# Attention loop of a fused adaLN block: causal masking moved into the score matmuls, query rotation moved from VectorE to GpSimd, and projections split around the second query transpose

A Trainium2 kernel in raw Bass, reviewed for correctness before it was run.

## The reference

~~~python
import numpy as np
import jax
import jax.numpy as jnp
def _softmax(x, axis=-1):
    return jax.nn.softmax(x, axis=axis)
def _gelu(x):
    return jax.nn.gelu(x, approximate=True)
def _silu(x):
    return jax.nn.silu(x)
def _sigmoid(x):
    return jax.nn.sigmoid(x)
def _layernorm(x, axis=-1, eps=1e-05):
    m = jnp.mean(x, axis=axis, keepdims=True)
    v = jnp.var(x, axis=axis, keepdims=True)
    return (x - m) / jnp.sqrt(v + eps)
def _scatter_add(tgt, idx, src, axis=0):
    return tgt.at[idx].add(src)
def _segment_sum(src, seg, n):
    return jax.ops.segment_sum(src, seg, n)
kernel_name = 'mk_adaln_d1_jaxref_r8_8ffec9'
def setup_inputs(seed: int=0):
    np.random.seed(seed)
    _w = jnp.asarray
    def _L0_attn_setup():
        import jax, jax.numpy as jnp
        import numpy as np
        B, S, HID = (1, 256, 256)
        H, KVH, HD = (32, 8, 64)
        THETA = 10000.0
        def _rotate_half(x):
            x1, x2 = jnp.split(x, 2, axis=-1)
            return jnp.concatenate([-x2, x1], axis=-1)
        def _rope_cos_sin(seq_len, head_dim, theta, dtype):
            inv_freq = 1.0 / theta ** (jnp.arange(0, head_dim, 2, dtype=jnp.float32) / head_dim)
            pos = jnp.arange(seq_len, dtype=jnp.float32)
            freqs = pos[:, None] * inv_freq[None, :]
            emb = jnp.concatenate([freqs, freqs], axis=-1)
            return (jnp.cos(emb).astype(dtype), jnp.sin(emb).astype(dtype))
        key = jax.random.key(seed)
        k0, k1, k2, k3, k4 = jax.random.split(key, 5)
        w = lambda k, shape: jax.random.normal(k, shape, dtype=jnp.float32) * 0.02
        return {'hidden_states': jax.random.normal(k0, (B, S, HID), dtype=jnp.float32), 'Wq': w(k1, (H * HD, HID)), 'Wk': w(k2, (KVH * HD, HID)), 'Wv': w(k3, (KVH * HD, HID)), 'Wo': w(k4, (HID, H * HD))}
    _L0_attn_in = _L0_attn_setup()
    def _L0_ffn_setup():
        import jax, jax.numpy as jnp
        import numpy as np
        TOP_K = 2
        LORA_SCALE = 32.0 / 16.0
        key = jax.random.key(seed)
        ks = jax.random.split(key, 11)
        B, S, D, F, E, R = (4, 128, 256, 704, 8, 16)
        sd, sf = (1.0 / np.sqrt(D), 1.0 / np.sqrt(F))
        return {'x': jax.random.normal(ks[0], (B, S, D), jnp.float32), 'gate_w': jax.random.normal(ks[1], (E, D), jnp.float32) * 0.02, 'w1': jax.random.normal(ks[2], (F, D), jnp.float32) * sd, 'w3': jax.random.normal(ks[3], (F, D), jnp.float32) * sd, 'w2': jax.random.normal(ks[4], (D, F), jnp.float32) * sf, 'a1': jax.random.normal(ks[5], (E, R, D), jnp.float32) * sd, 'b1': jax.random.normal(ks[6], (E, F, R), jnp.float32) * 0.01, 'a3': jax.random.normal(ks[7], (E, R, D), jnp.float32) * sd, 'b3': jax.random.normal(ks[8], (E, F, R), jnp.float32) * 0.01, 'a2': jax.random.normal(ks[9], (E, R, F), jnp.float32) * sf, 'b2': jax.random.normal(ks[10], (E, D, R), jnp.float32) * 0.01}
    _L0_ffn_in = _L0_ffn_setup()
    _L0_c = _w((lambda *s: np.random.randn(*s).astype(np.float32) * 0.05)(2, 256))
    _L0_wmod = _w((lambda *s: np.random.randn(*s).astype(np.float32) * 0.05)(256, 6 * 256) * 256 ** (-0.5))
    _d = {'L0_attn_hidden_states': _L0_attn_in['hidden_states'], 'L0_attn_Wq': _L0_attn_in['Wq'], 'L0_attn_Wk': _L0_attn_in['Wk'], 'L0_attn_Wv': _L0_attn_in['Wv'], 'L0_attn_Wo': _L0_attn_in['Wo'], 'L0_ffn_gate_w': _L0_ffn_in['gate_w'], 'L0_ffn_w1': _L0_ffn_in['w1'], 'L0_ffn_w3': _L0_ffn_in['w3'], 'L0_ffn_w2': _L0_ffn_in['w2'], 'L0_ffn_a1': _L0_ffn_in['a1'], 'L0_ffn_b1': _L0_ffn_in['b1'], 'L0_ffn_a3': _L0_ffn_in['a3'], 'L0_ffn_b3': _L0_ffn_in['b3'], 'L0_ffn_a2': _L0_ffn_in['a2'], 'L0_ffn_b2': _L0_ffn_in['b2'], 'L0_c': _L0_c, 'L0_wmod': _L0_wmod}
    _x0 = _d['L0_attn_hidden_states']
    _d['L0_attn_hidden_states'] = jax.random.normal(jax.random.fold_in(jax.random.key(seed), 1), (2, 512, 256), dtype=_x0.dtype)
    del _x0
    return _d
def reference(L0_attn_hidden_states, L0_attn_Wq, L0_attn_Wk, L0_attn_Wv, L0_attn_Wo, L0_ffn_gate_w, L0_ffn_w1, L0_ffn_w3, L0_ffn_w2, L0_ffn_a1, L0_ffn_b1, L0_ffn_a3, L0_ffn_b3, L0_ffn_a2, L0_ffn_b2, L0_c, L0_wmod):
    def _L0_attn_ref(hidden_states, Wq, Wk, Wv, Wo):
        import jax, jax.numpy as jnp
        import numpy as np
        B, S, HID = (1, 256, 256)
        H, KVH, HD = (32, 8, 64)
        THETA = 10000.0
        def _rotate_half(x):
            x1, x2 = jnp.split(x, 2, axis=-1)
            return jnp.concatenate([-x2, x1], axis=-1)
        def _rope_cos_sin(seq_len, head_dim, theta, dtype):
            inv_freq = 1.0 / theta ** (jnp.arange(0, head_dim, 2, dtype=jnp.float32) / head_dim)
            pos = jnp.arange(seq_len, dtype=jnp.float32)
            freqs = pos[:, None] * inv_freq[None, :]
            emb = jnp.concatenate([freqs, freqs], axis=-1)
            return (jnp.cos(emb).astype(dtype), jnp.sin(emb).astype(dtype))
        b, s, _ = hidden_states.shape
        dtype = hidden_states.dtype
        q = (hidden_states @ Wq.T).reshape(b, s, H, HD).transpose(0, 2, 1, 3)
        k = (hidden_states @ Wk.T).reshape(b, s, KVH, HD).transpose(0, 2, 1, 3)
        v = (hidden_states @ Wv.T).reshape(b, s, KVH, HD).transpose(0, 2, 1, 3)
        cos, sin = _rope_cos_sin(s, HD, THETA, dtype)
        apply_rope = lambda x: x * cos + _rotate_half(x) * sin
        q = apply_rope(q)
        k = apply_rope(k)
        groups = H // KVH
        k = jnp.repeat(k, groups, axis=1)
        v = jnp.repeat(v, groups, axis=1)
        scale = 1.0 / jnp.sqrt(jnp.asarray(HD, dtype=dtype))
        logits = jnp.einsum('bhqd,bhkd->bhqk', q, k) * scale
        causal = jnp.tril(jnp.ones((s, s), dtype=bool))
        logits = jnp.where(causal, logits, jnp.finfo(dtype).min)
        attn = jax.nn.softmax(logits, axis=-1)
        out = jnp.einsum('bhqk,bhkd->bhqd', attn, v)
        out = out.transpose(0, 2, 1, 3).reshape(b, s, H * HD)
        return out @ Wo.T
    def _L0_ffn_ref(x, gate_w, w1, w3, w2, a1, b1, a3, b3, a2, b2):
        import jax, jax.numpy as jnp
        import numpy as np
        TOP_K = 2
        LORA_SCALE = 32.0 / 16.0
        B, S, D = x.shape
        E = gate_w.shape[0]
        xf = x.reshape(B * S, D)
        N = xf.shape[0]
        logits = xf @ gate_w.T
        top_w, top_i = jax.lax.top_k(logits, TOP_K)
        routing = jax.nn.softmax(top_w, axis=-1)
        w_full = jnp.zeros((N, E), x.dtype).at[jnp.arange(N)[:, None], top_i].add(routing)
        base1 = xf @ w1.T
        base3 = xf @ w3.T
        def expert_step(acc, p):
            A1, B1, A3, B3, A2, B2, we = p
            h1 = base1 + xf @ A1.T @ B1.T * LORA_SCALE
            h3 = base3 + xf @ A3.T @ B3.T * LORA_SCALE
            act = jax.nn.silu(h1) * h3
            out = act @ w2.T + act @ A2.T @ B2.T * LORA_SCALE
            return (acc + we[:, None] * out, None)
        init = jnp.zeros((N, D), x.dtype)
        out, _ = jax.lax.scan(expert_step, init, (a1, b1, a3, b3, a2, b2, w_full.T))
        return out.reshape(B, S, D)
    x = L0_attn_hidden_states
    mod = (_silu(L0_c) @ L0_wmod).reshape(L0_c.shape[0], 6, 1, -1)
    sa, ca, ga, sb, cb, gb = (mod[:, 0], mod[:, 1], mod[:, 2], mod[:, 3], mod[:, 4], mod[:, 5])
    ga = (2 * (ga >= 0) - 1) * jnp.maximum(jnp.abs(ga), 0.25)
    gb = (2 * (gb >= 0) - 1) * jnp.maximum(jnp.abs(gb), 0.25)
    h = _layernorm(x, axis=-1) * (1 + ca) + sa
    x = x + ga * _L0_attn_ref(h, L0_attn_Wq, L0_attn_Wk, L0_attn_Wv, L0_attn_Wo)
    h = _layernorm(x, axis=-1) * (1 + cb) + sb
    x = x + gb * _L0_ffn_ref(h, L0_ffn_gate_w, L0_ffn_w1, L0_ffn_w3, L0_ffn_w2, L0_ffn_a1, L0_ffn_b1, L0_ffn_a3, L0_ffn_b3, L0_ffn_a2, L0_ffn_b2)
    return x
_drawn_inputs = setup_inputs
def setup_inputs(seed=0):
    import zlib
    import numpy as np
    out = dict(_drawn_inputs(seed))
    spreads = {}
    factors = {'L0_attn_Wq': 8.0,
     'L0_attn_Wk': 8.0,
     'L0_attn_Wv': 6.683,
     'L0_attn_Wo': 6.551,
     'L0_ffn_gate_w': 4.434,
     'L0_ffn_a1': 6.479,
     'L0_ffn_b1': 6.477,
     'L0_ffn_a3': 6.693,
     'L0_ffn_b3': 6.772,
     'L0_ffn_a2': 6.681,
     'L0_ffn_b2': 6.727}
    for name, (base, spread) in spreads.items():
        noise = np.random.default_rng([zlib.crc32(name.encode()), seed]).standard_normal(out[name].shape)
        drawn = base * np.exp(spread * noise) if base else spread * noise
        out[name] = jnp.asarray(drawn.astype(out[name].dtype))
    for name, factor in factors.items():
        out[name] = (out[name] * factor).astype(out[name].dtype)
    return out
~~~

## The kernel before

This version passed the check below.

Parts that the change does not touch are left out, as marked.

~~~python
from contextlib import ExitStack
import numpy as np
import concourse.bass as bass
from concourse import mybir
F32 = mybir.dt.float32
F16 = mybir.dt.float16
F32R = mybir.dt.float32r
ALU = mybir.AluOpType
ACT = mybir.ActivationFunctionType
AX = mybir.AxisListType
P = 128
B, S, D = 2, 512, 256
H, KVH, HD = 32, 8, 64
F, E, R = 704, 8, 16
T = S // P
DK = D // P
G = H // KVH
GROUPS = B * KVH
HEADS = B * H
QKV = (G + 2) * HD
ROT = (G + 1) * HD
FT = -(-F // P)
EPS = 1e-5
SHIFT_UNIT = 64.0
SHIFT_BIAS = 4.0 * HD ** 0.5 / SHIFT_UNIT
MASKED = -1.0e30
KEY_OFF = [0, 512, 896, 1152]
PROBS = 1280
LORA_SCALE = 2.0
def wait(eng, sem, value):
    if isinstance(value, int) and value < 1:
        return
    eng.wait_ge(sem, value)
def wait_apart(eng, sem, value, passed):
    wait(eng, sem, value)
    eng.sem_inc(passed, 1)
def block_kernel(nc, x, wqkv, wo, cos, sin, cT, wmod, w1T, w3T, w2T, gateT, a1T, a3T, b1T, b3T, a2T, b2T, out):
    ctx = ExitStack()
    with ctx:
        def sb(name, shape, dt=F32):
            return ctx.enter_context(nc.sbuf_tensor(name, shape, dt))
        def sem(name):
            return ctx.enter_context(nc.semaphore(name))
        ps = ctx.enter_context(nc.psum_tensor("ps", [P, 8, 512], F32))
# ... lines 45 to 73 left out
        def at_sb(name, shape, dt=F32):
            return attention_buffers.enter_context(nc.sbuf_tensor(name, shape, dt))
# ... lines 76 to 86 left out
        kT = at_sb("kT", [P, 2, 2, S], F16)
        vh = at_sb("vh", [P, 2, T, HD + 1], F16)
        vl = at_sb("vl", [P, 2, T, HD], F16)
        prob = at_sb("prob", [P, 2, PROBS])
        ph = at_sb("ph", [P, 2, PROBS], F16)
        pl = at_sb("pl", [P, 2, PROBS], F16)
        mx = at_sb("mx", [P, 2, T])
        rsum = at_sb("rsum", [P, T])
        on = at_sb("on", [P, 2, T, 2 * HD])
        oT_h, oT_l = (at_sb(f"oT_{k}", [P, 2, 2, S], F32R) for k in "hl")
        junk = at_sb("junk", [P, PROBS], F16)
        ident16 = at_sb("ident16", [P, P], F16)
        causal = at_sb("causal", [P, S])
        attention_buffers.close()
        w13_h, w13_l = (sb(f"w13_{k}", [P, 2, DK, F], F32R) for k in "hl")
        b13_h, b13_l = (sb(f"b13_{k}", [P, 2, F], F32R) for k in "hl")
        a13_h, a13_l = (sb(f"a13_{k}", [P, 2, DK, P], F32R) for k in "hl")
        w2_sb = sb("w2_sb", [P, FT, D])
        xn_f = sb("xn_f", [P, B, T, D])
        wide = sb("wide", [P, 5, T, P])
        sil = sb("sil", [P, 2, S])
        tm_h, tm_l = (sb(f"tm_{k}", [P, B, 4, S], F32R) for k in "hl")
        gsum = sb("gsum", [P, FT, S])
        av = sb("av", [P, 2, S])
        uT = sb("uT", [P, 2, S])
# ... lines 112 to 135 left out
        mod_add = sem("mod_add")
        ln_stat, ln_aggr, ln_eps, ln_sqrt, ln_rec = (sem(f"ln_{k}") for k in ("stat", "aggr", "eps", "sqrt", "rec"))
        ln_n1, ln_n2, ln_rstd, xn_ready, xnT_mm, hT_ready = (
            sem(k) for k in ("ln_n1", "ln_n2", "ln_rstd", "xn_ready", "xnT_mm", "hT_ready"))
        g_s, g_a, g_m, g_wide, g_mm, g_ready = (sem(f"g_{k}") for k in ("s", "a", "m", "wide", "mm", "ready"))
        proj_done, rope_done, rotk_ready, rotq_ready = (
            sem(k) for k in ("proj_done", "rope_done", "rotk_ready", "rotq_ready"))
        kh_ready, kl_ready, qh_ready, ql_ready = (sem(k) for k in ("kh_ready", "kl_ready", "qh_ready", "ql_ready"))
        vh_ready, v_ready = sem("vh_ready"), sem("v_ready")
        tk_done, tk_evac, ta_done, ta_evac, tb_done, tb_evac = (
            sem(k) for k in ("tk_done", "tk_evac", "ta_done", "ta_evac", "tb_done", "tb_evac"))
        s1_done, maxed, m_ready = sem("s1_done"), sem("maxed"), sem("m_ready")
        st_done, exp_done, sel_done, ph_ready, pl_ready = (
            sem(k) for k in ("st_done", "exp_done", "sel_done", "ph_ready", "pl_ready"))
        pv_done, rsum_ready, normed = sem("pv_done"), sem("rsum_ready"), sem("normed")
        ot_done, ot_evac, ot_low_done, op_done, op_added = (
            sem(k) for k in ("ot_done", "ot_evac", "ot_low_done", "op_done", "op_added"))
        wqh_ready, wql_ready, woh_ready, wol_ready = (
            sem(k) for k in ("wqh_ready", "wql_ready", "woh_ready", "wol_ready"))
        hh_ready, hl_ready, ld_w2 = sem("hh_ready"), sem("hl_ready"), sem("ld_w2")
        acc_zero = sem("acc_zero")
        dve_passed, pool_passed = sem("dve_passed"), sem("pool_passed")
        r_mul, r_add = sem("r_mul"), sem("r_add")
        fs = {k: sem("f_" + k) for k in (
            "h2", "gate_mm", "lg", "v1", "eq", "rv", "fi", "oh1", "mk2", "v2", "eq2", "rv2", "fi2", "oh2",
            "dv", "ex", "den", "w1", "w2", "wide", "dwide", "mT_mm", "mT", "t_mm", "tm", "tmh", "tml", "tmd_l",
# ... lines 162 to 168 left out
        y1, y2 = tm[:, 0, :].rearrange("p (a d) -> p a d", a=2), tm[:, 1, :].rearrange("p (a d) -> p a d", a=2)
        def form(par, item, t, ab):
            return src[:, par, item, t, ab, :]
        @block.sync
        def _(sp):
# ... lines 174 to 180 left out
            sp.dma_start(wo_sb[:, :, :], wo[:, 0:2, :]).then_inc(ld_wo, 16)
            sp.wait_ge(proj_done, 7)
            for g in range(1, KVH):
                sp.wait_ge(wqh_ready, g)
                sp.wait_ge(wql_ready, g)
                sp.dma_start(wq_sb[:, :, :], wqkv[g]).then_inc(ld_w, 16)
                if g == 1:
# ... lines 188 to 208 left out
        def _(pe):
# ... lines 210 to 225 left out
                        mm = pe.transpose(ps[:, bank0 + k, t * P:(t + 1) * P], buf[:, t, k * P:(k + 1) * P], ident[:, :])
                    mm.then_inc(done, 1)
            transpose_rows(0, 0, xn, xnT_mm, 0)
            def project_first(b, t, bank):
                for k in range(DK):
                    mm = pe.matmul(ps[:, bank, 0:QKV], hT[:, b, k, t * P:(t + 1) * P], wq_sb[:, k, :],
                                   start=(k == 0), stop=(k == DK - 1))
                mm.then_inc(proj_done, 1)
            def mm3(o, lh, ll, rh, rl, first, last):
                pe.matmul(o, lh, rh, start=first, stop=False)
                pe.matmul(o, lh, rl, start=False, stop=False)
                return pe.matmul(o, ll, rh, start=False, stop=last)
            def project(g, w, b, t, bank):
                for k in range(DK):
                    mm = mm3(ps[:, bank, 0:QKV], hT_h[:, b, k, t * P:(t + 1) * P], hT_l[:, b, k, t * P:(t + 1) * P],
                             wq_h[:, w, k, :], wq_l[:, w, k, :], k == 0, k == DK - 1)
                mm.then_inc(proj_done, 1)
            def tk(g, par):
                pe.wait_ge(kh_ready, g + 1)
                pe.wait_ge(kl_ready, g + 1)
                for ab in range(2):
                    for t in range(T):
                        mm = pe.transpose(ps[:, T_BANK, ab * 256 + t * 64:ab * 256 + (t + 1) * 64].bitcast(F16),
                                          form(par, G, t, ab), ident16[:, :])
                mm.then_inc(tk_done, 1)
            def tq(par, item, ab, done):
                for t in range(T):
                    mm = pe.transpose(ps[:, T_BANK, t * 64:(t + 1) * 64].bitcast(F16), form(par, item, t, ab), ident16[:, :])
                mm.then_inc(done, 1)
            def ta(m, par, item):
                pe.wait_ge(qh_ready, m + 1)
                tq(par, item, 0, ta_done)
            def tb(m, par, item):
                pe.wait_ge(ql_ready, m + 1)
                pe.wait_ge(m_ready, m + 1)
                tq(par, item, 1, tb_done)
            def s1(m, mpar, kpar, f):
                bank = S1_BANK + (mpar + f) % 2
                wait(pe, maxed, 3 * m + f - 1)
                off = 0
                for qt in ([3], [2], [0, 1])[f]:
                    n = (qt + 1) * P
                    mm = pe.matmul(ps[:, bank, off:off + n], qT[:, mpar, 0, qt * P:(qt + 1) * P], kT[:, kpar, 0, 0:n],
                                   start=True, stop=True)
                    off += n
                mm.then_inc(s1_done, 1)
            def st(n, npar, kpar, f):
                bank = ST_BANK + (npar + f) % 2
                wait(pe, exp_done, 3 * n + f - 1)
                off = 0
                for kt in ([0], [1], [2, 3])[f]:
                    w = S - kt * P
                    for ab in range(2):
                        mm = pe.matmul(ps[:, bank, off:off + w], kT[:, kpar, ab, kt * P:(kt + 1) * P],
                                       qT[:, npar, ab, kt * P:S], start=(ab == 0), stop=(ab == 1))
                    off += w
                mm.then_inc(st_done, 1)
            def pv(n, npar, g, vpar):
                pe.wait_ge(ph_ready, n + 1)
                pe.wait_ge(pl_ready, n + 1)
                pe.wait_ge(v_ready, g + 1)
                wait(pe, normed, n)
                for qt in range(T):
                    at = qt * (HD + 1)
                    for kt in range(qt + 1):
                        c = KEY_OFF[kt] + (qt - kt) * P
                        first, last = kt == 0, kt == qt
                        pe.matmul(ps[:, PV_BANK, at:at + HD + 1], ph[:, npar, c:c + P], vh[:, vpar, kt, :],
# ... lines 294 to 304 left out
            def op(gg, g, w, par, t, bank):
                pe.wait_ge(ot_low_done, 2 * gg + 2)
                pe.wait_ge(wol_ready, g + 1)
                for p in range(2):
# ... lines 309 to 314 left out
            for t in range(T):
                if t == 0:
                    pe.wait_ge(hT_ready, 2)
                if t >= 2:
                    pe.wait_ge(rope_done, t - 1)
                project_first(0, t, MISC_BANK + t % 2)
                if t == 1:
# ... lines 322 to 326 left out
            for t in range(T - 1):
                pe.wait_ge(rope_done, t + 3)
                project_first(1, t, MISC_BANK + t % 2)
            tk(0, 0)
            pe.wait_ge(tk_evac, 1)
            ta(0, 0, 0)
            pe.wait_ge(ta_evac, 1)
            for f in range(3):
                s1(0, 0, 0, f)
# ... lines 336 to 341 left out
            mm.then_inc(g_mm, 1)
            pe.wait_ge(ta_evac, 2)
            tb(0, 0, 0)
            pe.wait_ge(g_ready, 2)
            pe.wait_ge(hl_ready, B)
            def group(g, b, odd, known=None):
# ... lines 348 to 351 left out
                for j in range(G):
# ... lines 353 to 357 left out
                    if more1:
                        pe.wait_ge(ta_evac, n + 2)
                        if j == 3:
                            pe.wait_ge(tk_evac, gg + 2)
# ... lines 362 to 369 left out
                    if j == 0 and before > 1:
                        if after > 0:
                            pe.wait_ge(rope_done, 4 * gg + 7)
                        op(gg - 2, g - 1, before_w, par, 1, M1)
                    if j == 1 and before > 1:
                        pe.wait_ge(op_added, 4 * gg - 6)
                        op(gg - 2, g - 1, before_w, par, 2, M1)
                    if j == 2 and before > 1:
                        if after > 0:
                            pe.wait_ge(rope_done, 4 * gg + (9 if after > 1 else 8))
                        else:
                            pe.wait_ge(ot_low_done, 2 * gg - 1)
                        op(gg - 2, g - 1, before_w, par, 3, M0)
                    g1, w1 = (g, w_now) if b == 1 else (g - 1, before_w)
                    if j == 3 and before > 0:
                        if before > 1:
                            pe.wait_ge(op_added, 4 * gg - 4)
                        else:
                            pe.wait_ge(rope_done, 4 * gg + 9)
                        op(gg - 1, g1, w1, 1 - par, 0 if after else 1, M0)
                    if j > 1 and after == 0:
                        if j == 3:
                            pe.wait_ge(op_added, 4 * gg - 3)
                        op(gg - 1, g1, w1, 1 - par, 2 * j - 4, M1)
                    if j == 2 and after:
                        pe.wait_ge(tk_evac, gg + 2)
                        ta(n + 2, par2, item2)
                    elif more1:
                        if more2:
                            pe.wait_ge(ta_evac, n + 3)
                        tb(n + 1, par1, item1)
                    if j == 0 and after > 0:
                        if before > 0:
                            pe.wait_ge(ot_low_done, 2 * gg - 1)
                        else:
                            pe.wait_ge(rope_done, 4 * gg + 7)
                            pe.wait_ge(wql_ready, 1)
                        project(gg + 1, w_next if b == 1 else w_now, 1 - b, 3, M0)
                    if j > 0 and after > 1:
                        if j == 1:
                            pe.wait_ge(rope_done, 4 * gg + 8)
                            pe.wait_ge(wql_ready, g + 2)
                        elif j == 2:
                            if before > 0:
                                pe.wait_ge(ot_low_done, 2 * gg)
                        else:
                            pe.wait_ge(rope_done, 4 * gg + 10)
                        project(gg + 2, w_next, b, j - 1, M0 if j == 1 else M1)
                    if j == 2 and after:
                        pe.wait_ge(ta_evac, n + 3)
                        tb(n + 1, par1, item1)
                    if j == 1 and before > 0:
                        if before > 1:
                            pe.wait_ge(op_added, 4 * gg - 5)
                        else:
                            pe.wait_ge(rope_done, 4 * gg + 7)
                        ot(2 * gg - 1, 1, M1)
                    if j == 3:
                        if before > 0:
                            pe.wait_ge(op_added, 4 * gg - 3 if after else 4 * gg - 2)
                        else:
                            pe.wait_ge(rope_done, 4 * gg + 9)
                        ot(2 * gg, 0, M0)
                    if before > 0 or j > 0:
# ... lines 434 to 443 left out
            L = GROUPS - 1
            pe.wait_ge(op_added, 4 * L - 1)
            op(L - 1, KVH - 1, 1, 0, 3, M1)
            pv(HEADS - 1, 1, L, 1)
            pe.wait_ge(ot_low_done, 2 * L + 1)
            ot(2 * L + 1, 1, M0)
            for t in range(T):
# ... lines 451 to 492 left out
            def h_base(b, f):
# ... lines 494 to 499 left out
                elif i == 1:
                    pe.wait_ge(exp_done, 3 * HEADS)
                else:
                    pe.wait_ge(fs["p"], 2 * i - 2)
# ... lines 504 to 594 left out
        def _(act):
# ... lines 596 to 601 left out
            def root(b, k):
                act.wait_ge(ln_eps, k)
                act.activation(sd[:, b * T:(b + 1) * T], ve[:, b * T:(b + 1) * T], ACT.Sqrt).then_inc(ln_sqrt, 1)
            def modulate(b, bank0, add, done, base):
                for k in range(DK):
                    act.wait_ge(xnT_mm, base + 2 * b + k + 1)
                    act.activation(hT[:, b, k, :], ps[:, bank0 + k, :], ACT.Identity, bias=modT[:, add + k, b:b + 1],
                                   scale=modT[:, add + 2 + k, b:b + 1]).then_inc(done, 1)
            for b in range(B):
                root(b, b + 1)
# ... lines 612 to 615 left out
            def wq_high(g, w):
                if isinstance(g, int) and g == 0:
                    act.wait_ge(ld_w0, 16)
                else:
                    act.wait_ge(ld_w, 16 * g)
                    wait(act, proj_done, 8 * g - 8)
                act.activation(wq_h[:, w, :, :], wq_sb[:, :, :], ACT.Copy).then_inc(wqh_ready, 1)
            def wo_high(g, w):
                act.wait_ge(ld_wo, 16 * g + 16)
                wait(act, op_done, 8 * g - 7)
                act.activation(wo_h[:, w, :, :], wo_sb[:, :, :], ACT.Copy).then_inc(woh_ready, 1)
            wq_high(0, 0)
            def k_high(g, par):
                act.wait_ge(rotk_ready, g + 1)
                act.activation(src[:, par, G, :, :, 0:HD],
                               rot[:, :, G, :].unsqueeze(2).broadcast_to([P, T, 2, HD]), ACT.Copy).then_inc(kh_ready, 1)
            def q_high(m, par, item, g):
                act.wait_ge(rotq_ready, 2 * g + 1 + item // 2)
                act.activation(src[:, par, item, :, 0, :].rearrange("p t (c d) -> p t c d", c=2),
                               rot[:, :, item, :].unsqueeze(2).broadcast_to([P, T, 2, HD]), ACT.Copy).then_inc(qh_ready, 1)
            def v_high(g, par):
                act.wait_ge(rope_done, 4 * g + 4)
                wait(act, pv_done, 4 * g - 4)
                act.activation(vh[:, par, :, 0:HD], ra[:, par, :, ROT:QKV], ACT.Copy).then_inc(vh_ready, 1)
            def tk_out(g, par):
                act.wait_ge(tk_done, g + 1)
                act.activation(kT[:, par, :, :].rearrange("p a s -> p (a s)"), ps[:, T_BANK, :].bitcast(F16), ACT.Copy)\
                   .then_inc(tk_evac, 1)
            def ta_out(m, mpar):
                act.wait_ge(ta_done, m + 1)
                act.activation(qT[:, mpar, 0, :], ps[:, T_BANK, 0:256].bitcast(F16), ACT.Copy).then_inc(ta_evac, 1)
            def exps(n, npar, fills):
                if 0 in fills:
                    wait(act, pl_ready, n - 1)
                for f in fills:
                    act.wait_ge(st_done, 3 * n + f + 1)
                    w, off = (512, 384, 384)[f], (0, 512, 896)[f]
                    act.activation(prob[:, npar, off:off + w], ps[:, ST_BANK + (npar + f) % 2, 0:w], ACT.Exp,
                                   scale=HD ** -0.5).then_inc(exp_done, 1)
            def p_high(n, npar):
                act.wait_ge(sel_done, n + 1)
                wait(act, pv_done, n - 1)
                act.activation(ph[:, npar, :], prob[:, npar, :], ACT.Copy).then_inc(ph_ready, 1)
            def w13_high(c):
                if c == 0:
                    act.wait_ge(ld_ffn, 16 * 10)
                    act.wait_ge(proj_done, 4 * GROUPS)
                    act.wait_ge(rotk_ready, GROUPS)
                    act.wait_ge(rotq_ready, 2 * GROUPS)
                    act.wait_ge(v_ready, GROUPS)
                    act.wait_ge(kl_ready, GROUPS)
                    act.wait_ge(ql_ready, HEADS)
                    act.wait_ge(qh_ready, HEADS)
                    act.wait_ge(vh_ready, GROUPS)
                act.activation(w13_h[:, c, :, :], w13_sb[:, c, :, :], ACT.Copy).then_inc(fs["wh"], 1)
# ... lines 671 to 756 left out
            ot_out(2 * GROUPS - 1, 1, 1, MISC_BANK)
            act.wait_ge(proj_done, 4 * GROUPS)
            act.wait_ge(tb_done, HEADS)
            modulate_ffn(0, 0)
# ... lines 761 to 767 left out
            for b in range(B):
                for f in range(FT):
# ... lines 770 to 772 left out
                    for s in range(2):
                        act.wait_ge(fs["h_mm"] if s == 0 else fs["d_mm"], 2 * i + 1)
                        wait(act, fs["p"], 2 * i + s - 1)
                        act.activation(sil[0:m, s, :], ps[0:m, bank, :], ACT.Silu).then_inc(fs["silu"], 1)
                        if b == 0 and f == 1 and s == 0:
# ... lines 778 to 787 left out
        def _(dve):
# ... lines 789 to 823 left out
            def modulation_out(i, cols, c):
# ... lines 825 to 827 left out
                dve.wait_ge(mod_sb, i + 1)
                dve.tensor_scalar(modT[:, c:c + 2, :], modT[:, c:c + 2, :], 1.0, None, ALU.add).then_inc(mod_add, 1)
            dve.wait_ge(ld_x, 16)
            row_stats(0, 0)
# ... lines 832 to 836 left out
            def rope(g, par, t, bank):
                wait(dve, v_ready, g - 1)
                wait(dve, vh_ready, g - 1)
                wait(dve, rotk_ready, g - 1)
                wait(dve, rotq_ready, 2 * g - 2)
                dve.wait_ge(proj_done, 4 * g + t + 1)
                for o, table in ((ra, cos_sb), (rb, sin_sb)):
                    dve.tensor_tensor(o[:, par, t, 0:ROT].rearrange("p (h c) -> p h c", c=HD),
                                      ps[:, bank, 0:ROT].rearrange("p (h c) -> p h c", c=HD),
                                      table[:, t, :].unsqueeze(1).broadcast_to([P, G + 1, HD]), ALU.mult)
                dve.tensor_copy(ra[:, par, t, ROT:QKV], ps[:, bank, ROT:QKV]).then_inc(rope_done, 1)
            def rotate(par, items, done):
                hw = HD // 2
                for half in range(2):
# ... lines 851 to 853 left out
                    ins = dve.tensor_tensor(rot[:, :, items, lo:lo + hw], a[:, :, :, lo:lo + hw], s[:, :, :, hi:hi + hw],
                                            ALU.add)
                ins.then_inc(done, 1)
            def rotate_key(g, par):
                wait(dve, kh_ready, g)
                wait(dve, kl_ready, g)
                dve.wait_ge(rope_done, 4 * g + 4)
                rotate(par, slice(G, G + 1), rotk_ready)
            def rotate_queries(g, par, half):
                wait(dve, qh_ready, 4 * g - 2 + 2 * half)
                wait(dve, ql_ready, 4 * g - 2 + 2 * half)
                dve.wait_ge(rope_done, 4 * g + 4)
                rotate(par, slice(2 * half, 2 * half + 2), rotq_ready)
            def row_max(m, mpar, par, item):
                for f in range(3):
# ... lines 869 to 871 left out
                    for qt in ([3], [2], [0, 1])[f]:
# ... lines 873 to 875 left out
                        off += w
                    ins.then_inc(maxed, 1)
                dve.wait_ge(maxed, 3 * m + 3)
                dve.tensor_scalar(src[:, par, item, :, 1, HD:HD + 1], mx[:, mpar, :].unsqueeze(2), -1.0 / SHIFT_UNIT,
                                  SHIFT_BIAS, ALU.mult, ALU.add).then_inc(m_ready, 1)
            def tb_out(m, mpar):
                dve.wait_ge(tb_done, m + 1)
                dve.tensor_copy(qT[:, mpar, 1, :], ps[:, T_BANK, 0:256].bitcast(F16)).then_inc(tb_evac, 1)
            def norm(n, pair, p, half):
                dve.wait_ge(pv_done, n + 1)
                o = ps[:, PV_BANK, 0:T * (HD + 1)].rearrange("p (t c) -> p t c", c=HD + 1)
                dve.reciprocal(rsum[:, :].unsqueeze(2), o[:, :, HD:HD + 1]).then_inc(rsum_ready, 1)
                dve.wait_ge(rsum_ready, n + 1)
                wait(dve, ot_done, pair - 1)
                dve.tensor_tensor(on[:, p, :, half * HD:(half + 1) * HD], o[:, :, 0:HD],
                                  rsum[:, :].unsqueeze(2).broadcast_to([P, T, HD]), ALU.mult).then_inc(normed, 1)
            def ot_low(pair, par, p, bank):
                dve.wait_ge(ot_evac, pair + 1)
                dve.tensor_tensor(oT_l[:, par, p, :], ps[:, bank, :], oT_h[:, par, p, :].bitcast(F32), ALU.subtract)\
                   .then_inc(ot_low_done, 1)
            def op_add(g, b, t, bank):
                a = acc[:, b * T + t, :]
                dve.wait_ge(op_done, 4 * g + t + 1)
                dve.tensor_tensor(a, ps[:, bank, 0:D], a, ALU.add).then_inc(op_added, 1)
            def w1_low():
                dve.wait_ge(fs["wh"], 1)
# ... lines 902 to 914 left out
            for i, c in enumerate((4, 10)):
                gsrc = modT[:, c:c + 2, :]
                gs, gab = g_sign[:, 2 * i:2 * i + 2, :], g_abs[:, 2 * i:2 * i + 2, :]
                dve.tensor_scalar(gs, gsrc, 0.0, 2.0, ALU.is_ge, ALU.mult).then_inc(g_s, 1)
                dve.wait_ge(g_s, 2 * i + 1)
                dve.tensor_scalar(gs, gs, -1.0, None, ALU.add).then_inc(g_s, 1)
                dve.wait_ge(g_s, 2 * i + 2)
                dve.tensor_tensor(gab, gs, gsrc, ALU.mult).then_inc(g_a, 1)
# ... lines 923 to 929 left out
            def group(g, b, odd, known=None):
# ... lines 931 to 933 left out
                for j in range(G):
# ... lines 935 to 944 left out
                    if before > 0 or j > 1:
                        norm(n - 2, 2 * gg - 1 + j // 2, 1 - j // 2, jp)
                    if more1 and not (j == 2 and after > 0):
                        tb_out(n + 1, 1 - jp)
                    if j < 3 and before > 1:
                        op_add(gg - 2, b, j + 1, M1 if j < 2 else M0)
                    if j == 3 and before > 0:
                        op_add(gg - 1, 1 - b, 0 if after else 1, M0)
                    if j > 1 and after == 0:
                        op_add(gg - 1, 1 - b, 2 * j - 4, M1)
                    if j == 3 and after == 0:
                        w1_low()
                    if j in (1, 3) and after > 0:
                        rotate_queries(gg + 1, 1 - par, j // 2)
                    if j == 2 and after > 0:
                        tb_out(n + 1, 1 - jp)
                    if j == 0 and after > 0:
                        rope(gg + 1, 1 - par, 3, M0)
                        rotate_key(gg + 1, 1 - par)
                    if j > 0 and after > 1:
                        rope(gg + 2, par, j - 1, M0 if j == 1 else M1)
            group(0, 0, 0, 0)
            group(0, 1, 0, 1)
            with dve.Fori(1, KVH - 1, 2) as g:
                for odd in (1, 0):
                    group(g + (1 - odd), 0, odd)
# ... lines 971 to 973 left out
            L = GROUPS - 1
            def residual(b):
                a, xb = acc[:, b * T:(b + 1) * T, :], xs[:, b * T:(b + 1) * T, :]
                dve.tensor_tensor(a, a, gates[:, b, :].unsqueeze(1).broadcast_to([P, T, D]), ALU.mult).then_inc(r_mul, 1)
                dve.wait_ge(r_mul, b + 1)
                dve.tensor_tensor(xb, xb, a, ALU.add).then_inc(r_add, 1)
                dve.wait_ge(r_add, b + 1)
            norm(HEADS - 2, 2 * L + 1, 1, 0)
# ... lines 982 to 1029 left out
            def weights(b):
                k = b + 1
                dve.wait_ge(fs["ex"], k)
                dve.tensor_scalar(fs1[:, 5, :], fs1[:, 4, :], 1.0, None, ALU.add).then_inc(fs["den"], 1)
                dve.wait_ge(fs["den"], 3 * b + 1)
                dve.reciprocal(fs1[:, 6, :], fs1[:, 5, :]).then_inc(fs["den"], 1)
# ... lines 1036 to 1063 left out
            def activation_product(b, f, s):
# ... lines 1065 to 1069 left out
                dve.wait_ge(fs["p"], q + 1)
                wait(dve, fs["z_mm"], q - 1)
                if i > 0:
                    dve.wait_ge(fs["g"], i)
# ... lines 1074 to 1076 left out
            def store_sum(b):
                gb = gates[:, B + b, :].unsqueeze(1).broadcast_to([P, 2, D])
                for i in range(2):
# ... lines 1080 to 1084 left out
                    xb = xs[:, 2 * q:2 * q + 2, :]
                    dve.tensor_tensor(xb, xb, y, ALU.add).then_inc(fs["o"], 1)
            for b in range(B):
                for f in range(FT):
# ... lines 1089 to 1102 left out
                    dve.wait_ge(fs["o_mm"], 2)
                for s in range(2):
                    dve.tensor_tensor(uT[:, s, :], ps[:, 4 + s, :], maskT[b][:, s, :], ALU.mult).then_inc(fs["zm"], 1)
                dve.wait_ge(fs["zm"], 2 * b + 2)
                dve.tensor_tensor(uT[:, 1, :], uT[:, 1, :], uT[:, 0, :], ALU.add).then_inc(fs["u"], 1)
            store_sum(1)
        @block.gpsimd
        def _(pool):
            k_ones = sem("k_ones")
            pool.memset(ident[:, :], 0.0).then_inc(k_ones, 1)
            pool.memset(ident16[:, :], 0.0).then_inc(k_ones, 1)
            pool.memset(causal[:, :], 0.0).then_inc(k_ones, 1)
            pool.memset(src[:, :, :, :, :, :].rearrange("p a b c d e -> p (a b c d e)").bitcast(F32), 0.0).then_inc(k_ones, 1)
            pool.memset(vh[:, :, :, HD:HD + 1], 1.0).then_inc(k_ones, 1)
            pool.memset(acc[:, :, :], 0.0).then_inc(acc_zero, 1)
            for e in range(E):
                pool.memset(rev[:, e:e + 1], float(E - e)).then_inc(k_ones, 1)
            n_ones = 5 + E
            pool.wait_ge(k_ones, n_ones)
            for m in (ident, ident16):
                pool.affine_select(out=m[:, :], in_=m[:, :], compare_op=ALU.not_equal, fill=1.0, base=0,
                                   pattern=[[-1, P]], channel_multiplier=1).then_inc(k_ones, 1)
            diag = causal[:, S - P:S]
            pool.affine_select(out=diag, in_=diag, compare_op=ALU.is_ge, fill=MASKED, base=0,
                               pattern=[[-1, P]], channel_multiplier=1).then_inc(k_ones, 1)
            pool.memset(src[:, :, G, :, 1, HD:HD + 1], SHIFT_UNIT).then_inc(k_ones, 1)
            pool.wait_ge(k_ones, n_ones + 4)
            pool.wait_ge(acc_zero, 1)
            pool.memset(rsum[:, :], 0.0).then_inc(s_const, 1)
            def v_low(g, par):
                pool.wait_ge(vh_ready, g + 1)
                pool.tensor_tensor(vl[:, par, :, :], ra[:, par, :, ROT:QKV], vh[:, par, :, 0:HD], ALU.subtract)\
                    .then_inc(v_ready, 1)
            def k_low(g, par):
                pool.wait_ge(kh_ready, g + 1)
                pool.tensor_tensor(src[:, par, G, :, 0, HD:P], rot[:, :, G, :], src[:, par, G, :, 0, 0:HD],
                                   ALU.subtract).then_inc(kl_ready, 1)
            def q_low(m, par, item):
                pool.wait_ge(qh_ready, m + 1)
                pool.tensor_tensor(src[:, par, item, :, 1, 0:HD], rot[:, :, item, :], src[:, par, item, :, 0, 0:HD],
                                   ALU.subtract).then_inc(ql_ready, 1)
            def causal_zero(n, npar):
                for off, step, need in ((0, 512, 2), (896, 256, 3)):
                    wait_apart(pool, exp_done, 3 * n + need, pool_passed)
                    if step == 512:
                        v = prob[:, npar, 0:1024].rearrange("p (a c) -> p a c", a=2)[:, :, 0:P]
                    else:
                        v = prob[:, npar, 896:1280].rearrange("p (a c) -> p a c", a=3)[:, 0:3:2, :]
                    ins = pool.affine_select(out=v, in_=v, compare_op=ALU.is_ge, fill=0.0, base=0,
                                             pattern=[[0, 2], [1, P]], channel_multiplier=-1)
                ins.then_inc(sel_done, 1)
            def p_low(n, npar):
                pool.wait_ge(ph_ready, n + 1)
                wait(pool, pv_done, n - 1)
                pool.tensor_tensor(pl[:, npar, :], prob[:, npar, :], ph[:, npar, :], ALU.subtract).then_inc(pl_ready, 1)
            def w_low(lo, w, place, high, g, ready, done):
                pool.wait_ge(ready, g + 1)
                pool.tensor_tensor(lo[:, place, :, :], w[:, :, :], high[:, place, :, :].bitcast(F32), ALU.subtract)\
                    .then_inc(done, 1)
            def wq_low(g, place):
                w_low(wq_l, wq_sb, place, wq_h, g, wqh_ready, wql_ready)
            def wo_low(g, place):
                w_low(wo_l, wo_sb, place, wo_h, g, woh_ready, wol_ready)
            for b in range(B):
                pool.wait_ge(hh_ready, b + 1)
                pool.tensor_tensor(hT_l[:, b, :, :], hT[:, b, :, :], hT_h[:, b, :, :].bitcast(F32), ALU.subtract)\
                    .then_inc(hl_ready, 1)
            wq_low(0, 0)
            k_low(0, 0)
            q_low(0, 0, 0)
            q_low(1, 0, 1)
            def group(g, b, odd, known=None):
                gg, par = 2 * g + b, b
                after = GROUPS - 1 - known if known is not None else 3
                for j in range(G):
                    n, jp = 4 * gg + j, j % 2
                    par2, item2 = (par, j + 2) if j < 2 else (1 - par, j - 2)
                    causal_zero(n, jp)
                    if j < 2 or after > 0:
                        q_low(n + 2, par2, item2)
                    if j == 0:
                        v_low(gg, par)
                    if j == 1 and after > 0:
                        k_low(gg + 1, 1 - par)
                    if j == 0 and b == 0 and after > 1:
                        wq_low(g + 1, 1 - odd)
                    p_low(n, jp)
                    if j == 2 and b == 0:
                        wo_low(g, odd)
            group(0, 0, 0, 0)
            group(0, 1, 0, 1)
            with pool.Fori(1, KVH - 1, 2) as g:
                for odd in (1, 0):
                    group(g + (1 - odd), 0, odd)
                    group(g + (1 - odd), 1, odd)
            group(KVH - 1, 0, 1, GROUPS - 2)
            group(KVH - 1, 1, 1, GROUPS - 1)
# ... lines 1200 to 1217 left out
            for i in range(B * FT):
# ... lines 1219 to 1221 left out
                if f == 0 and i > 0:
                    pool.wait_ge(fs["o_mm"], 2)
                pool.tensor_tensor(gsum[0:m, f, :], av[0:m, 0, :], av[0:m, 1, :], ALU.add).then_inc(fs["g"], 1)
                if i == 0:
                    input_low(1)
                if i == 3:
                    difference_low(1)
def kernel(L0_attn_hidden_states, L0_attn_Wq, L0_attn_Wk, L0_attn_Wv, L0_attn_Wo, L0_ffn_gate_w, L0_ffn_w1,
# ... lines 1230 to 1259 left out
    args = [nc.dram_tensor(k, a.shape, mybir.dt.from_np(a.dtype), kind="ExternalInput").ap() for k, a in arrays.items()]
    args.append(nc.dram_tensor("out", (B, S, D), F32, kind="ExternalOutput").ap())
# ... lines 1262 to 1265 left out
~~~

## The change

The causal mask used to be applied by GpSimd on the exponentials, which put a GpSimd pass between each exp and the high half of the probabilities. Now TensorE adds -2^30 to the masked logits, through a scaled identity times a triangular fp16 matrix inside the open score accumulation, so exp itself gives zero. GpSimd's freed time takes over the steady-state query rotation from VectorE. On TensorE the QKV projections at j = 0, 1 and 3 are issued as two halves around the `tb` transpose, so that there is work to run while `tb` waits for its inputs.

~~~diff
--- before.py
+++ after.py
@@ -23,8 +23,9 @@
 EPS = 1e-5
 SHIFT_UNIT = 64.0
 SHIFT_BIAS = 4.0 * HD ** 0.5 / SHIFT_UNIT
 MASKED = -1.0e30
+MASK_UNIT = 2.0 ** 15
 KEY_OFF = [0, 512, 896, 1152]
 PROBS = 1280
 LORA_SCALE = 2.0
 def wait(eng, sem, value):
@@ -95,8 +96,10 @@
         on = at_sb("on", [P, 2, T, 2 * HD])
         oT_h, oT_l = (at_sb(f"oT_{k}", [P, 2, 2, S], F32R) for k in "hl")
         junk = at_sb("junk", [P, PROBS], F16)
         ident16 = at_sb("ident16", [P, P], F16)
+        mask_unit = at_sb("mask_unit", [P, P], F16)
+        mask_rows = at_sb("mask_rows", [P, P], F16)
         causal = at_sb("causal", [P, S])
         attention_buffers.close()
         w13_h, w13_l = (sb(f"w13_{k}", [P, 2, DK, F], F32R) for k in "hl")
         b13_h, b13_l = (sb(f"b13_{k}", [P, 2, F], F32R) for k in "hl")
@@ -144,10 +147,9 @@
         vh_ready, v_ready = sem("vh_ready"), sem("v_ready")
         tk_done, tk_evac, ta_done, ta_evac, tb_done, tb_evac = (
             sem(k) for k in ("tk_done", "tk_evac", "ta_done", "ta_evac", "tb_done", "tb_evac"))
         s1_done, maxed, m_ready = sem("s1_done"), sem("maxed"), sem("m_ready")
-        st_done, exp_done, sel_done, ph_ready, pl_ready = (
-            sem(k) for k in ("st_done", "exp_done", "sel_done", "ph_ready", "pl_ready"))
+        st_done, exp_done, ph_ready, pl_ready = (sem(k) for k in ("st_done", "exp_done", "ph_ready", "pl_ready"))
         pv_done, rsum_ready, normed = sem("pv_done"), sem("rsum_ready"), sem("normed")
         ot_done, ot_evac, ot_low_done, op_done, op_added = (
             sem(k) for k in ("ot_done", "ot_evac", "ot_low_done", "op_done", "op_added"))
         wqh_ready, wql_ready, woh_ready, wol_ready = (
@@ -234,13 +236,14 @@
             def mm3(o, lh, ll, rh, rl, first, last):
                 pe.matmul(o, lh, rh, start=first, stop=False)
                 pe.matmul(o, lh, rl, start=False, stop=False)
                 return pe.matmul(o, ll, rh, start=False, stop=last)
-            def project(g, w, b, t, bank):
-                for k in range(DK):
+            def project(g, w, b, t, bank, halves=(0, 1)):
+                for k in halves:
                     mm = mm3(ps[:, bank, 0:QKV], hT_h[:, b, k, t * P:(t + 1) * P], hT_l[:, b, k, t * P:(t + 1) * P],
                              wq_h[:, w, k, :], wq_l[:, w, k, :], k == 0, k == DK - 1)
-                mm.then_inc(proj_done, 1)
+                    if k == DK - 1:
+                        mm.then_inc(proj_done, 1)
             def tk(g, par):
                 pe.wait_ge(kh_ready, g + 1)
                 pe.wait_ge(kl_ready, g + 1)
                 for ab in range(2):
@@ -277,8 +280,10 @@
                     w = S - kt * P
                     for ab in range(2):
                         mm = pe.matmul(ps[:, bank, off:off + w], kT[:, kpar, ab, kt * P:(kt + 1) * P],
                                        qT[:, npar, ab, kt * P:S], start=(ab == 0), stop=(ab == 1))
+                        if ab == 0:
+                            pe.matmul(ps[:, bank, off:off + P], mask_unit[:, :], mask_rows[:, :], start=False, stop=False)
                     off += w
                 mm.then_inc(st_done, 1)
             def pv(n, npar, g, vpar):
                 pe.wait_ge(ph_ready, n + 1)
@@ -393,32 +398,36 @@
                         op(gg - 1, g1, w1, 1 - par, 2 * j - 4, M1)
                     if j == 2 and after:
                         pe.wait_ge(tk_evac, gg + 2)
                         ta(n + 2, par2, item2)
-                    elif more1:
+                    def projection(halves):
+                        if j == 0 and after > 0:
+                            if 0 in halves:
+                                if before > 0:
+                                    pe.wait_ge(ot_low_done, 2 * gg - 1)
+                                else:
+                                    pe.wait_ge(rope_done, 4 * gg + 7)
+                                    pe.wait_ge(wql_ready, 1)
+                            project(gg + 1, w_next if b == 1 else w_now, 1 - b, 3, M0, halves)
+                        if j > 0 and after > 1:
+                            if 0 in halves:
+                                if j == 1:
+                                    pe.wait_ge(rope_done, 4 * gg + 8)
+                                    pe.wait_ge(wql_ready, g + 2)
+                                elif j == 2:
+                                    if before > 0:
+                                        pe.wait_ge(ot_low_done, 2 * gg)
+                                else:
+                                    pe.wait_ge(rope_done, 4 * gg + 10)
+                            project(gg + 2, w_next, b, j - 1, M0 if j == 1 else M1, halves)
+                    first_half = (0,) if j != 2 else (0, 1)
+                    projection(first_half)
+                    if more1:
                         if more2:
                             pe.wait_ge(ta_evac, n + 3)
                         tb(n + 1, par1, item1)
-                    if j == 0 and after > 0:
-                        if before > 0:
-                            pe.wait_ge(ot_low_done, 2 * gg - 1)
-                        else:
-                            pe.wait_ge(rope_done, 4 * gg + 7)
-                            pe.wait_ge(wql_ready, 1)
-                        project(gg + 1, w_next if b == 1 else w_now, 1 - b, 3, M0)
-                    if j > 0 and after > 1:
-                        if j == 1:
-                            pe.wait_ge(rope_done, 4 * gg + 8)
-                            pe.wait_ge(wql_ready, g + 2)
-                        elif j == 2:
-                            if before > 0:
-                                pe.wait_ge(ot_low_done, 2 * gg)
-                        else:
-                            pe.wait_ge(rope_done, 4 * gg + 10)
-                        project(gg + 2, w_next, b, j - 1, M0 if j == 1 else M1)
-                    if j == 2 and after:
-                        pe.wait_ge(ta_evac, n + 3)
-                        tb(n + 1, par1, item1)
+                    if j != 2:
+                        projection((1,))
                     if j == 1 and before > 0:
                         if before > 1:
                             pe.wait_ge(op_added, 4 * gg - 5)
                         else:
@@ -652,9 +661,9 @@
                     w, off = (512, 384, 384)[f], (0, 512, 896)[f]
                     act.activation(prob[:, npar, off:off + w], ps[:, ST_BANK + (npar + f) % 2, 0:w], ACT.Exp,
                                    scale=HD ** -0.5).then_inc(exp_done, 1)
             def p_high(n, npar):
-                act.wait_ge(sel_done, n + 1)
+                act.wait_ge(exp_done, 3 * n + 3)
                 wait(act, pv_done, n - 1)
                 act.activation(ph[:, npar, :], prob[:, npar, :], ACT.Copy).then_inc(ph_ready, 1)
             def w13_high(c):
                 if c == 0:
@@ -953,10 +962,8 @@
                     if j > 1 and after == 0:
                         op_add(gg - 1, 1 - b, 2 * j - 4, M1)
                     if j == 3 and after == 0:
                         w1_low()
-                    if j in (1, 3) and after > 0:
-                        rotate_queries(gg + 1, 1 - par, j // 2)
                     if j == 2 and after > 0:
                         tb_out(n + 1, 1 - jp)
                     if j == 0 and after > 0:
                         rope(gg + 1, 1 - par, 3, M0)
@@ -1111,23 +1118,29 @@
             k_ones = sem("k_ones")
             pool.memset(ident[:, :], 0.0).then_inc(k_ones, 1)
             pool.memset(ident16[:, :], 0.0).then_inc(k_ones, 1)
             pool.memset(causal[:, :], 0.0).then_inc(k_ones, 1)
+            pool.memset(mask_unit[:, :], 0.0).then_inc(k_ones, 1)
+            pool.memset(mask_rows[:, :], 0.0).then_inc(k_ones, 1)
             pool.memset(src[:, :, :, :, :, :].rearrange("p a b c d e -> p (a b c d e)").bitcast(F32), 0.0).then_inc(k_ones, 1)
             pool.memset(vh[:, :, :, HD:HD + 1], 1.0).then_inc(k_ones, 1)
             pool.memset(acc[:, :, :], 0.0).then_inc(acc_zero, 1)
             for e in range(E):
                 pool.memset(rev[:, e:e + 1], float(E - e)).then_inc(k_ones, 1)
-            n_ones = 5 + E
+            n_ones = 7 + E
             pool.wait_ge(k_ones, n_ones)
             for m in (ident, ident16):
                 pool.affine_select(out=m[:, :], in_=m[:, :], compare_op=ALU.not_equal, fill=1.0, base=0,
                                    pattern=[[-1, P]], channel_multiplier=1).then_inc(k_ones, 1)
+            pool.affine_select(out=mask_unit[:, :], in_=mask_unit[:, :], compare_op=ALU.not_equal, fill=MASK_UNIT, base=0,
+                               pattern=[[-1, P]], channel_multiplier=1).then_inc(k_ones, 1)
+            pool.affine_select(out=mask_rows[:, :], in_=mask_rows[:, :], compare_op=ALU.is_ge, fill=-MASK_UNIT, base=0,
+                               pattern=[[1, P]], channel_multiplier=-1).then_inc(k_ones, 1)
             diag = causal[:, S - P:S]
             pool.affine_select(out=diag, in_=diag, compare_op=ALU.is_ge, fill=MASKED, base=0,
                                pattern=[[-1, P]], channel_multiplier=1).then_inc(k_ones, 1)
             pool.memset(src[:, :, G, :, 1, HD:HD + 1], SHIFT_UNIT).then_inc(k_ones, 1)
-            pool.wait_ge(k_ones, n_ones + 4)
+            pool.wait_ge(k_ones, n_ones + 6)
             pool.wait_ge(acc_zero, 1)
             pool.memset(rsum[:, :], 0.0).then_inc(s_const, 1)
             def v_low(g, par):
                 pool.wait_ge(vh_ready, g + 1)
@@ -1140,18 +1153,20 @@
             def q_low(m, par, item):
                 pool.wait_ge(qh_ready, m + 1)
                 pool.tensor_tensor(src[:, par, item, :, 1, 0:HD], rot[:, :, item, :], src[:, par, item, :, 0, 0:HD],
                                    ALU.subtract).then_inc(ql_ready, 1)
-            def causal_zero(n, npar):
-                for off, step, need in ((0, 512, 2), (896, 256, 3)):
-                    wait_apart(pool, exp_done, 3 * n + need, pool_passed)
-                    if step == 512:
-                        v = prob[:, npar, 0:1024].rearrange("p (a c) -> p a c", a=2)[:, :, 0:P]
-                    else:
-                        v = prob[:, npar, 896:1280].rearrange("p (a c) -> p a c", a=3)[:, 0:3:2, :]
-                    ins = pool.affine_select(out=v, in_=v, compare_op=ALU.is_ge, fill=0.0, base=0,
-                                             pattern=[[0, 2], [1, P]], channel_multiplier=-1)
-                ins.then_inc(sel_done, 1)
+            def rotate_queries(g, par, half):
+                wait(pool, qh_ready, 4 * g - 2 + 2 * half)
+                wait(pool, ql_ready, 4 * g - 2 + 2 * half)
+                pool.wait_ge(rope_done, 4 * g + 4)
+                hw, items = HD // 2, slice(2 * half, 2 * half + 2)
+                for side in range(2):
+                    a = ra[:, par, :, 0:ROT].rearrange("p t (h c) -> p t h c", c=HD)[:, :, items, :]
+                    s = rb[:, par, :, :].rearrange("p t (h c) -> p t h c", c=HD)[:, :, items, :]
+                    lo, hi = side * hw, (1 - side) * hw
+                    ins = pool.tensor_tensor(rot[:, :, items, lo:lo + hw], a[:, :, :, lo:lo + hw], s[:, :, :, hi:hi + hw],
+                                             ALU.add)
+                ins.then_inc(rotq_ready, 1)
             def p_low(n, npar):
                 pool.wait_ge(ph_ready, n + 1)
                 wait(pool, pv_done, n - 1)
                 pool.tensor_tensor(pl[:, npar, :], prob[:, npar, :], ph[:, npar, :], ALU.subtract).then_inc(pl_ready, 1)
@@ -1176,15 +1191,16 @@
                 after = GROUPS - 1 - known if known is not None else 3
                 for j in range(G):
                     n, jp = 4 * gg + j, j % 2
                     par2, item2 = (par, j + 2) if j < 2 else (1 - par, j - 2)
-                    causal_zero(n, jp)
                     if j < 2 or after > 0:
                         q_low(n + 2, par2, item2)
                     if j == 0:
                         v_low(gg, par)
                     if j == 1 and after > 0:
                         k_low(gg + 1, 1 - par)
+                    if j in (1, 3) and after > 0:
+                        rotate_queries(gg + 1, 1 - par, j // 2)
                     if j == 0 and b == 0 and after > 1:
                         wq_low(g + 1, 1 - odd)
                     p_low(n, jp)
                     if j == 2 and b == 0:
~~~

## The check

The check is the build for the chip, then a run in the instruction-level simulator with its race detector on. The run must end, and the outputs must be finite and agree with the reference within bounds. The ways it can end:

A. it passes
B. a data race: two accesses to the same memory (SBUF, PSUM or DRAM) that nothing orders, a PSUM bank conflict among them
C. a semaphore race: a wait that different increments can meet, or an increment or clear that is not ordered with a wait and can change what the wait sees
D. deadlock or hang: instructions wait on each other for ever, whether the build finds the cycle, the simulator stops, or the run times out
E. NaN or inf turns up in an output or on the way
F. wrong values: finite, but they differ from the reference by more than the check allows
G. a read of memory that was never written or still holds another tile's data, or an access out of bounds
H. the build refuses the kernel: no space, an operand or instruction that the hardware rules do not allow, or a check of the builder such as low-precision accumulation
I. the chip stops the program with an error

## The review, before the run

**Mask algebra.** `mask_rows` keeps 0 where `c - p >= 0` and takes -32768 where query < key. `mask_unit` is 32768 on the diagonal. The product is -2^30 exactly where the key partition exceeds the query column, which is the rule the removed `causal_zero` used. 2^15 is exact in fp16. After `scale=HD ** -0.5` the argument is about -1.3e8, so exp is 0. Unmasked entries gain only zeros.

**PSUM bits.** The mask matmul is `start=False` on `off:off+P`, a subset of what the `ab == 0` matmul has just written, so it adds. The Trainium skill's PSUM page says that a matmul without `first_mm` adds wherever the bit is set. For fill 2, `kt=3` clears bits only after `kt=2` has finished.

**Constants.** Seven memsets plus `E` = 8 give `n_ones` = 15. Five selects and one memset give `n_ones + 6`. TensorE first reads the masks after `kl_ready`, which GpSimd raises after that wait.

**prob/ph/pl.** `p_high` waits `exp_done, 3 * n + 3`, raised by earlier ScalarE work. `exps` still waits `pl_ready, n - 1` before reusing `prob`. That also covers the `p_low(n-2)` read of `ph`.

**rotq_ready.** VectorE makes the first two increments in the prologue, and GpSimd makes 2 × 15 more, for a total of 32 = `2 * GROUPS`. GpSimd's first one follows `rope_done >= 8`, later in VectorE order than the prologue rotations. It also follows `q_low(2)`, whose `qh_ready` 3 implies that ScalarE has passed `rotq_ready` 2. No wait can be met by the wrong engine's increment.

**rot, ra, rb.** `rotate_queries` waits `qh_ready` and `ql_ready` at 4g-2+2·half, so both readers of the old items are done. `rope_done, 4 * g + 4` covers its inputs. `rope(g)` waits `rotq_ready, 2 * g - 2`, which is exactly the rotation of group g-2, the last reader of that parity in `rb`. Only the second add carries `then_inc`; completion on one engine is in order, as the old `causal_zero` already assumed.

**Lost VectorE ordering.** `q_low(m)` overwrites `src` that `tb(m-8)` read, and one old chain ran through VectorE's rotation. GpSimd has now passed `p_low(m-3)`, which follows exp and `st(m-3)` on TensorE, after `tb(m-8)`. This is closed.

**GpSimd blocking.** At j=1, `k_low(gg+1)` already needs the key rotation that follows `rope_done` 4gg+8, so the new wait adds nothing. The rotation stands before `p_low(n)` and needs only `p_low(n-1)` before it. ScalarE needs it for head 4gg+4, which TensorE transposes at j=2. The ScalarE loop is not shown. A cycle would need `q_high` a step earlier than the `n+2` pattern that TensorE and GpSimd use.

**TensorE order.**
- j=0: half 0 waits `ot_low_done, 2 * gg - 1` before `tb(n+1)`. VectorE's `ot_low` can only be in the omitted lines ahead of `tb_out`, so no cycle.
- j=1: `rope_done` 4gg+8 comes from VectorE's step 0, fed by the projection's second half from TensorE's step 0.
- j=3: `rope_done` 4gg+10 comes from step 2.
- j=2: the order is unchanged: `ta`, projection, `tb`.

The M0/M1 reuse waits moved with half 0. `tb` writes `T_BANK`, so the open sum keeps its bits. `proj_done` fires once, at `k == DK - 1`.

**Overlay and space.** `causal` shifts by 512 bytes. The new tiles are last read by `st(63)`, before `pv(62)` and therefore before VectorE's closing `norm`. `w13_high` still waits for all 32 rotations. The SBUF total is not visible; 512 bytes per partition is small. `sel_done` has no visible use left.

**Least trusted.** The cross-engine loop GpSimd `rotate_queries` → ScalarE `q_high` → `p_high` → `p_low`, because ScalarE's order is hidden.

A 0.86, B 0.03, C 0.02, D 0.04, E 0.005, F 0.02, G 0.005, H 0.015, I 0.005.

Forecast: A

## The result

The version passed the check.

## Why

The version passed, so the ordering and the numbers held in that run. These are the places that carried the risk.

**The mask inside an open sum.** `mask_rows` keeps 0 where column minus partition is at least 0 and holds -32768 elsewhere. `mask_unit` is 32768 on the diagonal, so each masked logit receives a single product, -2^30. After `scale=HD ** -0.5` the exponent is about -1.3e8 and the result is 0. The mask matmul is `start=False, stop=False` and follows the `ab == 0` matmul, which has just written those columns, so it adds.
- With `start=True` it would clear the bank's written-bits, and the `ab == 1` matmul would overwrite the first term in every column past `off + P` (not run).
- With a unit of 2^16 the fp16 constant would overflow to inf, and inf times 0 gives NaN (not run).

For fill 2 the diagonal blocks start at columns 0 and 256. They match `KEY_OFF` entries 896 and 1152.

**Two engines raising `rotq_ready`.** VectorE's prologue makes 2 increments. GpSimd makes 2 for each gg from 0 to 14, which is 30. The total of 32 is what `act.wait_ge(rotq_ready, 2 * GROUPS)` asks for. GpSimd's first increment comes at gg=0, j=1, after `q_low(2)` has waited for `qh_ready` 3. That value needs ScalarE's `q_high(2)`, which itself waited for `rotq_ready` 2. The third increment therefore cannot stand in for either of the first two.

**Buffer reuse around the rotation.** In group gg the call has g = gg+1 and waits for `qh_ready` and `ql_ready` at 4gg+2 for the first half and 4gg+4 for the second. These are exactly the readers of the old items in `rot`. In the other direction, `rope` for group g waits for `rotq_ready` at 2g-2, the count after both rotations of group g-2, which had the same parity in `ra` and `rb`. `rope` also waits for `v_ready` at g-1, which GpSimd raises in `v_low(g-2)`, later in its queue than the rotations it made for group g-2, so this count is not the sole guard.

**GpSimd's queue.** At j=1 the rotation needs `rope_done` 4gg+8. The preceding `k_low(gg+1)` already depends on that through `rotate_key`. ScalarE's `q_high(4gg+4)` needs `rotq_ready` 2gg+3, which this call supplies; `q_low(4gg+4)` stands one step later, at j=2. Moving the rotation behind that `q_low` would make GpSimd wait for its own later increment (not run).

**The split projection.** Before the change, `tb` preceded the whole projection at j = 0, 1 and 3. Nothing that `tb` waited for there can need the second half, which still follows it. GpSimd's rotation is new among the sources of `tb`: the rotations ahead of the `q_low` in question wait for `rope_done` counts fed by projections from earlier TensorE steps. The new order only puts `tb` behind the first half's waits:
- `rope_done` 4gg+8 comes from VectorE's step 0, and `wql_ready` g+2 beside it from the `wq_low(g+1)` of GpSimd's step 0 with b = 0.
- `rope_done` 4gg+10 comes from VectorE's step 2.
- At gg = 0, `rope_done` 7 and `wql_ready` 1 come from the prologues of VectorE and GpSimd.
- `ot_low_done` 2gg-1 cannot come from the visible part of VectorE's step, which runs from `norm` to the last `rope`, so `ot_low` stands ahead of `tb_out`.

`proj_done` still rises once per projection, under `if k == DK - 1`.

**Probabilities.** `p_high` now waits for `exp_done` at 3n+3, the third exp of that head. `exps` still waits for `pl_ready` before it rewrites `prob`.

**Not settled.** ScalarE's group order, the SBUF total and the owners of the overlaid bytes stand in lines left out. The pass shows they caused no fault but does not show the lines themselves. No timing is shown.

## On a chip

The Trainium skill's "ScalarE: Activation LUTs" page gives exp of -Inf as 0 but no measured value near -1.3e8, so the chip's result for a masked logit rests on the saturation cubic that the table holds for large negative inputs and was not run. The accumulation of the mask follows rules which the skill's "PSUM — Partial Sum Buffer" page reports as measured on trn2. Whether the GpSimd rotation and the split projections save time is shown by nothing above.

## The review in hindsight

The forecast was right. Two steps decided it. One followed `rotq_ready` across both engines: 2 + 2 × 15 = 32, with `q_low(2)` and its `qh_ready` 3 showing that GpSimd cannot raise the count early. The other took the `rope_done` waits at j = 1 and 3 and the `ot_low_done` wait that now stand ahead of `tb` and placed the VectorE work that meets them; it did not trace the `rope_done` 7 wait at gg = 0 or the `wql_ready` waits that moved with them.

The review also found the less obvious loss: with the rotation gone from VectorE, the path through it from the old `tb(m-8)` to `q_low(m)` was gone. It gave another through `p_low(m-3)`, exp and `st(m-3)`.

One claim was firmer than the visible code allows. "The new tiles are last read by `st(63)`, before `pv(62)`" depends on the order of `st` and `pv` inside TensorE's group, which stands in lines left out. The pass is consistent with it but does not prove that exact order. A shorter argument for part of the split was available: `tb` used to precede the whole projection, so its old sources cannot depend on the half that still follows it. The GpSimd rotation, a new source, still had to be traced.

## What to carry to other kernels

When work moves to another engine, recount every semaphore it raises as a sum over both engines, and show that the new engine's first increment cannot come before the old engine's last. Then look for orderings the old engine supplied only by its queue order, and find a new path for each. When a block is split around another instruction, check the waits that moved ahead of it, any source of that instruction which the same change moved to another engine, and that the instruction leaves the bank of the open sum alone. A mask added inside an open PSUM sum must be issued after the starting matmul, without the start flag, and its constants must be finite in their dtype.
